# A change to a kernel

A Trainium2 kernel in raw Bass. Each change is traced through the code before it is run; then its result is given, and at the end why.

## The inputs

The reference program's inputs, by name, type and shape:

~~~text
L0_attn_x: float32 [16, 256, 128]
L0_attn_gamma: float32 [1, 1, 128]
L0_attn_beta: float32 [1, 1, 128]
L0_attn_w_qkv: float32 [128, 384]
L0_attn_w_out: float32 [128, 128]
L0_attn_b_out: float32 [128]
L0_ffn_gate_w: float32 [8, 128]
L0_ffn_w1: float32 [8, 128, 128]
L0_ffn_w2: float32 [8, 128, 128]
L0_ffn_w3: float32 [8, 128, 128]
L0_ffn_sw1: float32 [128, 128]
L0_ffn_sw2: float32 [128, 128]
L0_ffn_sw3: float32 [128, 128]
L0_ffn_expert_bias: float32 [8]
L1_attn_Wq: float32 [128, 1024]
L1_attn_Wk: float32 [128, 1024]
L1_attn_Wv: float32 [128, 1024]
L1_attn_Wo: float32 [1024, 128]
L1_attn_Kq: float32 [16, 64, 64]
L1_attn_Kk: float32 [16, 64, 64]
L1_ffn_Wqkv: float32 [6, 128, 3072]
L1_ffn_q_scale: float32 [6, 64]
L1_ffn_k_scale: float32 [6, 64]
L1_ffn_Wo: float32 [6, 1024, 128]
L1_ffn_ln_g: float32 [6, 128]
L1_ffn_ln_b: float32 [6, 128]
L1_ffn_W1: float32 [6, 128, 682]
L1_ffn_b1: float32 [6, 682]
L1_ffn_W2: float32 [6, 341, 128]
L1_ffn_b2: float32 [6, 128]
~~~

## The kernel

This version passes the check below. Parts that the changes do not touch are left out, as marked.

~~~python
from contextlib import ExitStack
import numpy as np
import concourse.bass as bass
from concourse import mybir
F32 = mybir.dt.float32
F32R = mybir.dt.float32r
BF16 = mybir.dt.bfloat16
I32 = mybir.dt.int32
ACT = mybir.ActivationFunctionType
ALU = mybir.AluOpType
AX = mybir.AxisListType
P = 128
D = 128
NBLK = 32
NSEQ = 16
SEQ = 256
H = 16
HD = 64
INNER = H * HD
PAIRS = H // 2
DEPTH = 6
WIN = 32
FH = 341
FT = [(0, 128), (128, 128), (256, 85)]
# ... lines 25 to 31 stand in the diff
def norm_stats(nc, ctx, X, tag, residual=None):
    def sb(name, shape):
        return ctx.enter_context(nc.sbuf_tensor(name + tag, shape, F32))
    mean = sb("mean", [P, NBLK])
    rstd = sb("rstd", [P, NBLK])
    with ExitStack() as inner:
        def sem(name):
            return inner.enter_context(nc.semaphore(name + tag))
        st = inner.enter_context(nc.sbuf_tensor("lst" + tag, [P, NBLK, 6], F32))
        mv = inner.enter_context(nc.sbuf_tensor("lmv" + tag, [P, NBLK, 2], F32))
# ... lines 42 to 48 stand in the diff
        powered = sem("powered")
        block = inner.enter_context(nc.Block())
        parts = [slice(0, NBLK // 2), slice(NBLK // 2, NBLK)]
        @block.vector
        def _(dve):
            dve.memset(half[:], -0.5).then_inc(half_set, 1)
            if residual is not None:
                for part in parts:
                    dve.tensor_tensor(X[:, part], X[:, part], residual[:, part], ALU.add).then_inc(with_residual, 1)
            for a, part in enumerate(parts):
                if residual is not None:
                    dve.wait_ge(with_residual, a + 1)
# ... lines 61 to 68 left out
                dve.tensor_scalar(ve[:, part], mv[:, part, 1], EPS_LN, None, ALU.add).then_inc(kept, 1)
                dve.tensor_copy(mean[:, part], mv[:, part, 0])
        @block.gpsimd
        def _(pool):
            pool.wait_ge(half_set, 1)
            for a, part in enumerate(parts):
                pool.wait_ge(kept, a + 1)
# ... lines 76 to 78 left out
def norm_stage(nc, X, tag, residual=None):
    with ExitStack() as ctx:
        mean, rstd = norm_stats(nc, ctx, X, tag, residual)
        applied = ctx.enter_context(nc.semaphore("applied" + tag))
        block = ctx.enter_context(nc.Block())
        @block.vector
        def _(dve):
            for b in range(NBLK):
                dve.tensor_scalar(X[:, b], X[:, b], mean[:, b:b + 1], rstd[:, b:b + 1],
                                  ALU.subtract, ALU.mult).then_inc(applied, 1)
def linear_stage(nc, X, c, w):
    with ExitStack() as ctx:
        def sb(name, shape, dt=F32):
            return ctx.enter_context(nc.sbuf_tensor(name, shape, dt))
        counters = []
        def sem(name):
            counters.append(ctx.enter_context(nc.semaphore(name)))
            return counters[-1]
        def psum(name):
            return ctx.enter_context(nc.psum_tensor(name, [P, 512], F32))
# ... lines 99 to 117 left out
        oT = sb("a_oT", [P, GS, SEQ])
        A = [psum("a_A0"), psum("a_A1")]
        K = [psum("a_K0"), psum("a_K1")]
        VB = [psum("a_V0"), psum("a_V1")]
        R = [psum("a_R0"), psum("a_R1")]
        loaded = ctx.enter_context(nc.semaphore("a_loaded"))
        normed = sem("a_normed")
# ... lines 125 to 143 left out
        def _(sp):
# ... lines 145 to 150 left out
            sp.dma_start(bout[:], w["b_out"].rearrange("(o d) -> o d", o=1).to_broadcast([P, D])).then_inc(loaded, 16)
# ... lines 152 to 271 left out
def expert_stage(nc, X, c, w):
    NE = 8
    with ExitStack() as ctx:
        def sb(name, shape, dt=F32):
            return ctx.enter_context(nc.sbuf_tensor(name, shape, dt))
        counters = []
        def sem(name):
            counters.append(ctx.enter_context(nc.semaphore(name)))
            return counters[-1]
        def psum(name):
            return ctx.enter_context(nc.psum_tensor(name, [P, 512], F32))
# ... lines 283 to 294 left out
        first = sb("e_first", [P, NBLK])
        one = sb("e_one", [P, 2, NBLK, NE])
# ... lines 297 to 323 left out
        mixed = sem("e_mixed")
# ... lines 325 to 490 left out
def feature_stage(nc, X, c, w):
    with ExitStack() as ctx:
        def sb(name, shape, dt=F32):
            return ctx.enter_context(nc.sbuf_tensor(name, shape, dt))
        counters = []
        def sem(name):
            counters.append(ctx.enter_context(nc.semaphore(name)))
            return counters[-1]
        def psum(name, n=512):
            return ctx.enter_context(nc.psum_tensor(name, [P, n], F32))
# ... lines 501 to 507 left out
        raw = sb("g_raw", [P, 2, 2, INNER])
# ... lines 509 to 513 left out
        V = sb("g_V", [P, 2, 2, H, HD + 1])
        qT = sb("g_qT", [P, 2, H, SEQ])
        kT = sb("g_kT", [P, 2, H, SEQ])
        at = sb("g_at", [P, 2, 3 * P])
# ... lines 518 to 520 left out
        oT = sb("g_oT", [P, PAIRS, SEQ])
        sco = [psum("g_sco0"), psum("g_sco1")]
        tur = psum("g_tur")
        wop = tur
        acc = [psum("g_acc0"), psum("g_acc1")]
        gen = psum("g_gen")
        trn = [psum("g_trn0"), psum("g_trn1")]
# ... lines 528 to 533 left out
        proj_drained = sem("g_proj_drained")
        turn_full = sem("g_turn_full")
        turn_kept = sem("g_turn_kept")
# ... lines 537 to 545 left out
        mixed = sem("g_mixed")
        z_kept = sem("g_z_kept")
        z_recip = sem("g_z_recip")
        head_out = sem("g_head_out")
# ... lines 550 to 567 left out
        def _(pe):
# ... lines 569 to 591 left out
            def scores(n, par, h, first):
                N = n * H + h
                if h == 0:
                    pe.wait_ge(turn_kept, count(n * F_TURN + F_TURN))
                    pe.wait_ge(proj_drained, count(n * F_PROJ + F_PROJ))
                if not (first and h < 2):
                    pe.wait_ge(masked, count(N - 1))
                s = sco[h % 2]
                pe.matmul(s[:, 0:SEQ], kT[:, par, h, 0:P], qT[:, par, h], start=True, stop=True)
                pe.matmul(s[:, SEQ:SEQ + P], kT[:, par, h, P:SEQ], qT[:, par, h, P:SEQ],
                          start=True, stop=True).then_inc(scored, 1)
            def mix(n, par, h, first=False):
                N = n * H + h
                pe.wait_ge(masked, count(N + 1))
                if h % 2 == 0 and not (first and h < 4):
                    pe.wait_ge(head_out, count(n * PAIRS + h // 2 - 1))
                a, o = at[:, h % 2], (h % 2) * 130
                bank = acc[h // 2 % 2]
                pe.matmul(bank[:, o:o + 65], a[:, 0:P], V[:, par, 0, h], start=True, stop=True)
                pe.matmul(bank[:, o + 65:o + 130], a[:, P:SEQ], V[:, par, 0, h], start=True, stop=False)
                pe.matmul(bank[:, o + 65:o + 130], a[:, SEQ:SEQ + P], V[:, par, 1, h],
                          start=False, stop=True).then_inc(mixed, 1)
# ... lines 614 to 714 left out
            def heads(n, par, first=False, ahead=2):
                for h in range(H):
                    if ahead >= 1:
                        project(n + 1, 1 - par, h)
                    if ahead >= 2:
                        project(n + 2, par, h - H)
                    if ahead >= 1:
                        exponentials(n + 1, h)
                    if ahead >= 2:
                        exponentials(n + 2, h - H)
                    if h in F_OUT_TURN_STEPS:
                        drain_out(n, F_OUT_TURN_STEPS.index(h))
                    if h + H in F_OUT_TURN_STEPS and not first:
                        drain_out(n - 1, F_OUT_TURN_STEPS.index(h + H))
# ... lines 729 to 746 left out
        def _(dve):
# ... lines 748 to 786 left out
            def mask(n, h, first):
                N = n * H + h
# ... lines 789 to 791 left out
                dve.tensor_tensor(at[:, h % 2], sco[h % 2][:, 0:3 * P], tri[:], ALU.mult).then_inc(masked, 1)
            def drain_pair(n, r, first=False):
                Q = n * PAIRS + r
                dve.wait_ge(mixed, count(n * H + 2 * r + 2))
# ... lines 796 to 804 left out
                dve.tensor_tensor(on[:, :, 2 * r:2 * r + 2].rearrange("p k h d -> p h k d"), a[:, :, :, 0:HD],
                                  zi.rearrange("p (h k) -> p h k", h=2)[:, :, :, None].to_broadcast([P, 2, 2, HD]),
                                  ALU.mult).then_inc(head_out, 1)
# ... lines 808 to 811 left out
            def heads(n, par, first=False, ahead=2):
                for h in range(H):
                    if (h - F_DRAIN_LAG) % 2 == 0:
                        if h >= F_DRAIN_LAG:
                            drain_pair(n, (h - F_DRAIN_LAG) // 2, first)
                        elif not first:
                            drain_pair(n - 1, PAIRS + (h - F_DRAIN_LAG) // 2)
# ... lines 819 to 829 left out
            dve.memset(V[:].rearrange("p a k h d -> p (a k h) d")[:, :, HD:HD + 1], 1.0).then_inc(ones_set, 1)
            dve.wait_ge(loaded, LOADED)
            for j in range(4):
# ... lines 833 to 835 left out
                dve.tensor_copy(to[:, :, a], sco[a][:].rearrange("p (r f) -> p r f", f=HD)).then_inc(fold_kept, 1)
# ... lines 837 to 895 left out
PROJ = 13
TURN = 8
NEWTON = 11
PROJ_ORDER = [(k, part, a) for k in range(2) for part in range(2) for a in range(2)] \
# ... lines 900 to 906 stand in the diff
LAST_STEP = 29
# ... lines 908 to 914 left out
SCORE_STEPS = (0, 8)
HIGHEST_STEPS = (4, 12)
# ... lines 917 to 923 stand in the diff
SPLIT_STEPS = (6, 8, 10)
ROWS = 16
def slot_index(n, slot, head=False, tail=False):
    if slot < 9:
        return n * PROJ + (slot if head else slot - 4 if slot < 5 else slot - 2)
    return (n + 1) * PROJ - 4 + (slot - 9 if tail else (5, 6, 11, 12)[slot - 9])
def slot_place(slot, head=False, tail=False):
    if slot < 9:
        return slot if head or slot < 5 else slot + 2
    return slot - 9 if tail else (5, 6, 11, 12)[slot - 9]
def slot_qkv(k, part):
    return 1 + PROJ_ORDER.index((k, part, 1))
# ... lines 936 to 942 stand in the diff
        counters = []
        def sem(name):
            counters.append(ctx.enter_context(nc.semaphore(name)))
            return counters[-1]
        wqkv_hi = sb("wqkv_hi", [P, 3 * INNER], F32R)
        wqkv_lo = sb("wqkv_lo", [P, 3 * INNER], F32R)
# ... lines 949 to 956 left out
        b2 = sb("b2", [P, D])
# ... lines 958 to 960 left out
        mask = sb("mask", [P, 512], BF16)
        identb = sb("identb", [P, P], BF16)
# ... lines 963 to 969 stand in the diff
        wqkv = spare[:, 0:3 * INNER]
# ... lines 971 to 973 left out
        rs = sb("rs", [P, 4 * H])
# ... lines 975 to 989 stand in the diff
            return ap if len(shape) == 1 else ap.rearrange("p (a n) -> p a n", a=shape[0])
        mask32 = within(0, 512)
        xs4 = within(0, 4, D)
        xn = within(512, 4, D)
# ... lines 994 to 1005 left out
        def psum(name, banks=1):
            shape = [P, 512] if banks == 1 else [P, banks, 512]
            return ctx.enter_context(nc.psum_tensor(name, shape, F32))
        sco = psum("sco", 2)
        acc = [psum("acc0"), psum("acc1")]
        wop = psum("wop")
        gen0 = psum("gen0")
        trn = psum("trn")
        aux = psum("aux")
        gate_ps, up_ps, out_ps = [sco[:, 0], sco[:, 1]], [acc[0][:], acc[1][:]], aux
# ... lines 1016 to 1018 left out
        const_in = ctx.enter_context(nc.semaphore("const_in"))
        wqkv_in = ctx.enter_context(nc.semaphore("wqkv_in"))
        attn_w_in = ctx.enter_context(nc.semaphore("attn_w_in"))
# ... lines 1022 to 1027 stand in the diff
        w1_high = sem("w1_high")
        w1_low = sem("w1_low")
# ... lines 1030 to 1034 left out
        proj_drained = sem("proj_drained")
        turn_full = sem("turn_full")
        turn_kept = sem("turn_kept")
# ... lines 1038 to 1046 left out
        lowered = sem("lowered")
        exped = sem("exped")
# ... lines 1049 to 1055 stand in the diff
        attn_added = sem("attn_added")
        f_staged = sem("f_staged")
# ... lines 1058 to 1077 left out
        def _(sp):
# ... lines 1079 to 1081 left out
            sp.dma_start(mask32, c["mask"]).then_inc(const_in, 16)
            def load_attn(l):
                sp.wait_ge(rotated, count(l * NSEQ * 4))
                sp.wait_ge(const_in, 32)
                sp.dma_start(wqkv, w["Wqkv"][bass.ds(l, 1)].rearrange("o d n -> (o d) n")).then_inc(wqkv_in, 16)
                sp.wait_ge(tables, count(l))
                sp.wait_ge(const_in, 32)
                sp.dma_start(qks[:, 0], w["q_scale"][bass.ds(l, 1)].to_broadcast([P, HD])).then_inc(attn_w_in, 16)
                sp.dma_start(qks[:, 1], w["k_scale"][bass.ds(l, 1)].to_broadcast([P, HD])).then_inc(attn_w_in, 16)
                sp.wait_ge(projected, count(l * NSEQ))
                sp.wait_ge(const_in, 32)
                sp.dma_start(wo[:], w["Wo"][bass.ds(l, 1)].rearrange("o (r p) n -> p (o r) n", p=P)).then_inc(attn_w_in, 16)
            def load_ffn(l):
                sp.wait_ge(f_added, count(l * 8))
                sp.wait_ge(const_in, 32)
                sp.dma_start(w1[:], w["W1"][bass.ds(l, 1)].rearrange("o d n -> (o d) n")).then_inc(ffn_w_in, 16)
                sp.dma_start(w2[:, 0:2], w["W2"][bass.ds(l, 1), 0:256].rearrange("o (r p) n -> p (o r) n", p=P)).then_inc(ffn_w_in, 16)
                sp.dma_start(w2[0:85, 2], w["W2"][bass.ds(l, 1), 256:FH].rearrange("o p n -> (o p) n")).then_inc(ffn_w_in, 16)
                sp.dma_start(b1[:], w["b1"][bass.ds(l, 1)].rearrange("o p t -> (o p) t")).then_inc(ffn_w_in, 16)
                sp.dma_start(lng[:], w["ln_g"][bass.ds(l, 1)].rearrange("o (p i) -> (o p) i", i=1)).then_inc(ffn_w_in, 16)
# ... lines 1102 to 1118 stand in the diff
                pe.matmul(to, a_hi, b_lo, start=True, stop=False)
                pe.matmul(to, a_lo, b_hi, start=False, stop=False)
                return pe.matmul(to, a_hi, b_hi, start=False, stop=True)
            def project(n, par, step, single=False, head=False, tail=False):
# ... lines 1123 to 1126 left out
                gen = gen_of(place, single)
                at = slot_index(n, slot, head, tail)
                pe.wait_ge(proj_drained, count(at if single or place < 2 else at - 1))
                if slot == 0:
                    pe.wait_ge(staged, count(n + 1))
                    for k in range(2):
                        t = pe.transpose(gen[:, k * P:(k + 1) * P], xs[:, k], c["ident"][:])
                else:
                    k, part, a = PROJ_ORDER[slot - 1]
                    at = part * INNER + a * 512
# ... lines 1137 to 1154 stand in the diff
                    pe.wait_ge(lowered, count(N))
                    for hp in range(2):
                        pe.matmul(sco[:, hp], identb[:], mask[:], start=True, stop=True)
                r = 4 * o + j
                for k in range(2):
                    for g in range(4):
                        q = k * P + g * WIN
                        back = 0 if q == 0 else WIN
                        at = (2 * j + k) * HD + WIN - back
# ... lines 1164 to 1192 stand in the diff
                    pe.wait_ge(head_out, count(4 * n + 4))
                    pe.wait_ge(attn_added, count(n))
                for r in range(PAIRS):
                    t = pe.matmul(wop[:, k * P:(k + 1) * P], oT[:, r, k * P:(k + 1) * P], wo[:, r],
                                  start=(r == 0), stop=(r == PAIRS - 1))
                if k == 1:
# ... lines 1199 to 1220 stand in the diff
                    pe.wait_ge(attn_w_in, (l + 1) * ATTN_W)
                    pe.wait_ge(wqkv_high, count(l + 1))
                    pe.wait_ge(wqkv_low, count(l + 1))
                project(n + 1, 1, step - STEPS, True)
                project(n, 0, step, True, head=True)
                turn_qk(n, 0, step)
            def attention(l):
# ... lines 1228 to 1234 stand in the diff
                heads(n + NSEQ - 2, 0, ahead=1)
                heads(n + NSEQ - 1, 1, ahead=0)
                for step in range(STEPS, LAST_STEP + 1):
                    attend(n + NSEQ - 1, 1, step, tail=True)
# ... lines 1239 to 1254 left out
            def f_hidden(m, t):
                at, rows = FT[t]
# ... lines 1257 to 1265 left out
                split_product(gate_ps[t % 2][0:rows, :], w1_hi[:, FH + at:FH + at + rows],
                              w1_lo[:, FH + at:FH + at + rows], xnT_hi[:], xnT_lo[:]).then_inc(f_gate, 1)
# ... lines 1268 to 1287 left out
            def layer(l, last):
                attention(l)
                pe.wait_ge(attn_added, count((l + 1) * NSEQ))
                pe.wait_ge(ffn_w_in, (l + 1) * FFN_W)
                pe.wait_ge(w1_high, count(l + 1))
                pe.wait_ge(w1_low, count(l + 1))
                f_in(8 * l)
                f_return(8 * l)
                f_norm(8 * l)
                if last:
                    with pe.Fori(0, 7) as g:
                        feed(l, g, True, False)
                    feed(l, 7, False, False)
                else:
                    for g in range(8):
                        feed(l, g, g < 7, True)
            pe.wait_ge(filled, count(FILLED))
# ... lines 1305 to 1311 left out
        def _(act):
            def project(n, par, step, single=False, first=False, head=False, tail=False):
# ... lines 1314 to 1316 left out
                gen = gen_of(slot_place(slot, head, tail), single)
                act.wait_ge(proj_full, count(slot_index(n, slot, head, tail) + 1))
                if slot == 0:
                    act.activation(xT_hi[0:64, par, 0:SEQ], gen[0:64, 0:SEQ], ACT.Copy)
                    act.activation(xT_hi[64:128, par, 1:SEQ + 1], gen[64:128, 0:SEQ], ACT.Copy).then_inc(x_high, 1)
                else:
# ... lines 1323 to 1360 stand in the diff
                cols = slice(piece * INNER, (piece + 1) * INNER)
                t = act.activation(wqkv_hi[:, cols], wqkv[:, cols], ACT.Copy)
                if piece == 2:
                    t.then_inc(wqkv_high, 1)
            def split_w1(l):
                act.wait_ge(ffn_w_in, (l + 1) * FFN_W)
                act.activation(w1_hi[:], w1[:], ACT.Copy).then_inc(w1_high, 1)
            def heads(n, par, first=False, ahead=2, split=None):
                for h in range(STEPS):
                    if not first:
                        attend(n - 1, h + STEPS)
                    attend(n, h)
                    if ahead >= 2:
# ... lines 1374 to 1387 stand in the diff
                heads(n, 0, first=True)
                with act.Fori(0, NSEQ // 2 - 2) as i:
# ... lines 1390 to 1426 left out
            def layer(l, last):
                act.preload_act_table(ACT.Exp)
                attention(l, last)
                act.preload_act_table(ACT.Gelu)
                act.wait_ge(attn_added, count((l + 1) * NSEQ))
                act.wait_ge(ffn_w_in, (l + 1) * FFN_W)
                f_shift(8 * l)
                f_affine(8 * l)
                if last:
                    with act.Fori(0, 7) as g:
                        feed(l, g, True, False)
                    feed(l, 7, False, False)
                else:
                    for g in range(8):
                        feed(l, g, g < 7, True)
            act.wait_ge(filled, count(DVE_FILLS))
            act.activation(xT_hi[64:128, :, 0], zero[64:128, 0:2], ACT.Copy)
            act.activation(xT_lo[64:128, :, 0], zero[64:128, 0:2], ACT.Copy).then_inc(filled, 1)
# ... lines 1445 to 1453 left out
        def _(dve):
            def heads_of(ap):
                return ap.rearrange("p (h d) -> p h d", d=HD)
            def reduce_sq(n, k, part, head):
                j = 2 * k + part
                dve.wait_ge(proj_drained, count(slot_index(n, slot_qkv(k, part), head) + 1))
# ... lines 1460 to 1471 left out
            def inverse(n):
                at = n * NEWTON
                dve.wait_ge(reduced, count(n * 4 + 4))
                dve.tensor_scalar(hx[:], ss[:], 1e-24, 0.5, ALU.max, ALU.mult).then_inc(newton, 1)
                dve.wait_ge(newton, count(at + 1))
                dve.tensor_scalar(seed[:].bitcast(I32), hx[:].bitcast(I32), 1, None,
                                  ALU.arith_shift_right).then_inc(newton, 1)
                dve.wait_ge(newton, count(at + 2))
# ... lines 1480 to 1482 left out
                for i in range(3):
                    dve.wait_ge(newton, count(at + 3 + 3 * i))
                    dve.tensor_tensor(na[:], rs[:], hx[:], ALU.mult).then_inc(newton, 1)
                    dve.wait_ge(newton, count(at + 4 + 3 * i))
                    dve.scalar_tensor_tensor(out=na[:], in0=na[:], scalar=-1.0, in1=rs[:],
                                             op0=ALU.mult, op1=ALU.mult).then_inc(newton, 1)
                    dve.wait_ge(newton, count(at + 5 + 3 * i))
                    dve.scalar_tensor_tensor(out=rs[:], in0=na[:], scalar=1.5, in1=rs[:],
                                             op0=ALU.add, op1=ALU.mult).then_inc(newton if i < 2 else inv_norm, 1)
            def project(n, par, step, head=False):
                if step == PROJ_STEPS[0]:
                    low_x(n, par)
                for j in range(4):
# ... lines 1496 to 1499 left out
                        cosine(n, par, k, part)
                    if step == ADD_STEPS[j]:
# ... lines 1502 to 1513 stand in the diff
                N = 2 * n + o
                dve.wait_ge(exped, count(N + 1))
# ... lines 1516 to 1536 stand in the diff
                dve.tensor_tensor(x, x, wop[:, 0:SEQ].rearrange("p (k d) -> p k d", k=2),
                                  ALU.add).then_inc(attn_added, 1)
# ... lines 1539 to 1557 stand in the diff
                    if ahead >= 1:
                        project(n + 1, 1 - par, h)
            def low_x(n, par):
# ... lines 1561 to 1563 left out
                dve.tensor_tensor(xT_lo[64:128, par, 1:SEQ + 1], gen0[64:128, 0:SEQ],
                                  xT_hi[64:128, par, 1:SEQ + 1].bitcast(F32), ALU.subtract).then_inc(proj_drained, 1)
            def make_tables(l):
                dve.wait_ge(attn_w_in, (l + 1) * ATTN_W)
# ... lines 1568 to 1578 left out
            def prepare(l, step):
                n = l * NSEQ
                project(n + 1, 1, step - STEPS)
                project(n, 0, step, head=True)
            def attention(l):
# ... lines 1584 to 1590 stand in the diff
                heads(l, NSEQ - 2, 0, ahead=1)
                heads(l, NSEQ - 1, 1, ahead=0)
                for step in range(STEPS, LAST_STEP + 1):
                    attend(n + NSEQ - 1, step, l, NSEQ - 1)
# ... lines 1595 to 1645 left out
            def layer(l, last):
                attention(l)
                dve.wait_ge(ffn_w_in, (l + 1) * FFN_W)
                f_stat(8 * l)
                f_normal(8 * l)
                f_low_part(8 * l)
                if last:
                    with dve.Fori(0, 7) as g:
                        feed(l, g, True, False)
                    feed(l, 7, False, False)
                else:
                    for g in range(8):
                        feed(l, g, g < 7, True)
                        if g == 0:
                            make_tables(l + 1)
            dve.memset(half[:], -0.5).then_inc(filled, 1)
# ... lines 1662 to 1668 stand in the diff
            make_tables(0)
            for step in range(FIRST_STEP, STEPS):
                prepare(0, step)
            dve.wait_ge(x_kept, 16)
            if DEPTH > 1:
                with dve.Fori(0, DEPTH - 1) as l:
                    layer(l, last=False)
            layer(DEPTH - 1, last=True)
        @block.gpsimd
        def _(pool):
            def sine(n, par, k, part, first, head):
                j = n * 4 + 2 * k + part
                pool.wait_ge(proj_drained, count(slot_index(n, slot_qkv(k, part), head) + 1))
# ... lines 1682 to 1689 left out
            def scale(n, par, k, part):
# ... lines 1691 to 1694 left out
                at = (2 * k + part) * H
                pool.tensor_tensor(x, x, rs[:, at:at + H][:, :, None].to_broadcast([P, H, HD]),
                                   ALU.mult).then_inc(rotated, 1)
            def stage(l, s):
                if isinstance(s, int):
                    if s > 0:
                        pool.wait_ge(proj_full, count(slot_index(l * NSEQ + s - 1, 0, head=s == 1) + 1))
                    pool.tensor_tensor(xs[:], X[:, 2 * s:2 * s + 2], zero[:, None, :].to_broadcast([P, 2, D]),
                                       ALU.add).then_inc(staged, 1)
                else:
                    pool.wait_ge(proj_full, count(slot_index(l * NSEQ + s - 1, 0) + 1))
# ... lines 1706 to 1715 left out
            def normalise(n, o):
                N = 2 * n + o
                pool.wait_ge(recips, count(N + 1))
                pool.tensor_tensor(E[:, o], E[:, o], rden[:, o][:, :, None].to_broadcast([P, ROWS, HD]),
                                   ALU.mult).then_inc(normed, 1)
            def attend(n, step):
                for o in range(2):
                    if step == NORM_STEPS[o]:
                        normalise(n, o)
            def heads(l, s, par, first=False, ahead=2):
                for h in range(STEPS):
                    if not first:
                        attend(l * NSEQ + s - 1, h + STEPS)
                    attend(l * NSEQ + s, h)
                    if ahead >= 2:
                        project(l, s + 2, par, h - STEPS)
                    if ahead >= 1:
                        project(l, s + 1, 1 - par, h)
# ... lines 1734 to 1742 left out
            def f_stage(l, g):
# ... lines 1744 to 1746 left out
                if isinstance(g, int):
                    pool.tensor_tensor(xs4, x, zero[:, None, :].to_broadcast([P, 4, D]), ALU.add).then_inc(f_staged, 1)
# ... lines 1749 to 1752 left out
                pool.tensor_tensor(x, x, b2[:, None, :].to_broadcast([P, 4, D]), ALU.add).then_inc(f_bias, 1)
# ... lines 1754 to 1760 left out
            def layer(l, last):
# ... lines 1762 to 1774 left out
                pool.wait_ge(ffn_w_in, (l + 1) * FFN_W)
# ... lines 1776 to 1784 left out
            pool.wait_ge(filled, count(FILLED))
# ... lines 1786 to 1793 left out
def network(nc, c, w, out):
    with ExitStack() as ctx:
        X = ctx.enter_context(nc.sbuf_tensor("X", [P, NBLK, D], F32))
        ident = ctx.enter_context(nc.sbuf_tensor("ident", [P, P], F32))
        x_in = ctx.enter_context(nc.semaphore("x_in"))
        x_out = ctx.enter_context(nc.semaphore("x_out"))
        with nc.Block() as block:
            @block.sync
            def _(sp):
# ... lines 1803 to 1805 left out
                sp.dma_start(ident[:], c["ident"]).then_inc(x_in, 16)
                sp.wait_ge(x_in, 16 * (NSEQ + 1))
        c = dict(c, ident=ident)
        def part(prefix):
            return {k[len(prefix):]: v for k, v in w.items() if k.startswith(prefix)}
        linear_stage(nc, X, c, part("L0_attn_"))
        norm_stage(nc, X, "_n0")
        expert_stage(nc, X, c, part("L0_ffn_"))
        norm_stage(nc, X, "_n1")
# ... lines 1815 to 1823 stand in the diff
                for s in range(NSEQ):
                    sp.dma_start(out[s].rearrange("(k p) d -> p k d", p=P),
                                 X[:, 2 * s:2 * s + 2, :]).then_inc(x_out, 16)
                sp.wait_ge(x_out, 16 * NSEQ)
def shape_constants():
    f = np.float32
    half = np.arange(0, HD, 2, dtype=f)
# ... lines 1831 to 1833 left out
    base = (half + f(0.4 * HD)) / f(1.4 * HD)
# ... lines 1835 to 1837 left out
    for part, s in enumerate((scale, f(1.0) / scale)):
# ... lines 1839 to 1844 left out
    mask = np.stack([near & ((j >= WIN) | (g > 0)), near], 1)
    mask = np.tile(np.where(mask, f(0.0), f(NEG)).reshape(P, 2 * HD), (1, 4))
    j = np.arange(P)[None, :]
    upper = (i <= j).astype(f)
    return {
# ... lines 1850 to 1854 left out
        "rank8": np.tile(np.arange(8, 0, -1, dtype=f), (P, 1)),
    }
def laid_out(inputs):
    a = {k: np.asarray(v) for k, v in inputs.items()}
    turn = {"L0_ffn_gate_w": (1, 0), "L0_ffn_sw1": (1, 0), "L0_ffn_sw2": (1, 0), "L0_ffn_sw3": (1, 0),
            "L0_ffn_w1": (2, 0, 1), "L0_ffn_w2": (2, 0, 1), "L0_ffn_w3": (2, 0, 1)}
    for k, axes in turn.items():
# ... lines 1862 to 1867 stand in the diff
        for t, (at, rows) in enumerate(FT):
            tiles[:, :rows, 3 * side + t] = b1[:, FH * side + at:FH * side + at + rows]
    a["L1_ffn_b1"] = tiles
    return {k: np.ascontiguousarray(v) for k, v in a.items()}
# ... lines 1872 to 1885 left out
~~~

## The check

Each version is built for the chip and then run in the instruction-level simulator with its race detector on. The run must end, and the outputs must be finite and agree with the reference within bounds. A version can fail by a data race, a semaphore race, a deadlock, NaN or inf, wrong values, a read of memory that it has not written, or a refusal by the build. The simulator fills memory that was never written with NaN and refuses most reads of bytes that still belong to an earlier tile.

## Change 1, to the kernel above

~~~diff
--- before.py
+++ after.py
@@ -25,7 +25,7 @@
 EPS_LN = 1e-5
 NEG = -1.0e30
 MAGIC = float(np.array([0x5EF759DF], np.uint32).view(np.float32)[0])
-DVE_FILLS = 7
+DVE_FILLS = 8
 FILLED = DVE_FILLS + 1
 def count(n):
     return n + 1
@@ -42,7 +42,7 @@
         ve = inner.enter_context(nc.sbuf_tensor("lve" + tag, [P, NBLK], F32))
         half = inner.enter_context(nc.sbuf_tensor("lhalf" + tag, [P, NBLK], F32))
         half_set = sem("half_set")
-        with_residual = sem("with_residual")
+        with_residual = None if residual is None else sem("with_residual")
         stats = sem("stats")
         means = sem("means")
         kept = sem("kept")
@@ -900,7 +900,7 @@
     + [(0, 2, 0), (1, 2, 0), (0, 2, 1), (1, 2, 1)]
 PROJ_STEPS = (-15, -14, -13, -12, -11, -9, -8, -7, -6, 5, 6, 13, 14)
 TURN_ORDER = [(0, 0, 0), (0, 1, 0), (1, 0, 0), (1, 1, 0), (0, 0, 1), (0, 1, 1), (1, 0, 1), (1, 1, 1)]
-TURN_STEPS = (4, 5, 7, 9, 10, 12, 13, 15)
+TURN_STEPS = (4, 5, 7, 9, 12, 13, 14, 15)
 TURNED_FOR = (4, 8)
 STEPS = 16
 FIRST_STEP = -16
@@ -917,7 +917,7 @@
 EXP_STEPS = (5, 13)
 TOTAL_STEPS = (7, 15)
 NORM_STEPS = (9, 17)
-SCATTER_STEPS = (10, 18)
+FLIP_STEPS = (10, 18)
 MIX_STEPS = (14, 22)
 DRAIN_STEPS = (16, 24)
 OUT_STEPS = (27, 28)
@@ -936,7 +936,7 @@
 def beside_feed(g, t):
     at = FIRST_STEP + 5 * (g - 1) + (0, 1, 3)[t]
     return () if g == 0 else range(min(at, STEPS), min(at + (1, 2, 2)[t], STEPS))
-def deep_stage(nc, X, c, w, kept, qT):
+def deep_stage(nc, X, c, w, kept, raw):
     with ExitStack() as ctx:
         def sb(name, shape, dt=F32):
             return ctx.enter_context(nc.sbuf_tensor(name, shape, dt))
@@ -963,7 +963,6 @@
         xs = sb("xs", [P, 2, D])
         xT_hi = sb("xT_hi", [P, 2, SEQ + 1], F32R)
         xT_lo = sb("xT_lo", [P, 2, SEQ + 1], F32R)
-        raw = sb("raw", [P, 2, 2, 2, INNER])
         spare = sb("spare", [P, 4 * INNER])
         t2 = spare[:, 0:2 * INNER].rearrange("p (a n) -> p a n", a=2)
         sq = spare[:, 2 * INNER:4 * INNER].rearrange("p (a n) -> p a n", a=2)
@@ -975,15 +974,17 @@
         na = sb("na", [P, 4 * H])
         magic = sb("magic", [P, 4 * H])
         half = sb("half", [P, 4])
-        V = sb("V", [P, 2, 2, INNER])
-        kT = sb("kT", [P, 2, PAIRS, SEQ])
+        V = sb("V", [P, 2, INNER])
+        Vw = sb("Vw", [P, 2, 2, 4, INNER // 2])
+        qT = sb("qT", [P, PAIRS, SEQ])
+        kT = sb("kT", [P, PAIRS, SEQ])
         mx = sb("mx", [P, ROWS])
         den = sb("den", [P, 2, ROWS])
         rden = sb("rden", [P, 2, ROWS])
-        prT = sb("prT", [P, 2, ROWS, P + WIN])
+        E = sb("E", [P, 2, ROWS, HD])
         room = sb("room", [P, 4096])
         oT = room[:, 0:PAIRS * SEQ].rearrange("p (r t) -> p r t", t=SEQ)
-        E = room[:, PAIRS * SEQ:4096].rearrange("p (o s j) -> p o s j", o=2, s=ROWS)
+        prT = room[:, PAIRS * SEQ:4096].rearrange("p (o s t) -> p o s t", o=2, t=P)
         def within(start, *shape):
             size = int(np.prod(shape))
             ap = room[:, start:start + size]
@@ -1022,6 +1023,7 @@
         ffn_w_in = ctx.enter_context(nc.semaphore("ffn_w_in"))
         x_kept = ctx.enter_context(nc.semaphore("x_kept"))
         x_back = ctx.enter_context(nc.semaphore("x_back"))
+        v_moved = [ctx.enter_context(nc.semaphore("v_moved0")), ctx.enter_context(nc.semaphore("v_moved1"))]
         filled = sem("filled")
         wqkv_high = sem("wqkv_high")
         wqkv_low = sem("wqkv_low")
@@ -1049,7 +1051,8 @@
         totalled = sem("totalled")
         recips = sem("recips")
         normed = sem("normed")
-        scattered = sem("scattered")
+        p_turned = sem("p_turned")
+        p_kept = sem("p_kept")
         mixed = sem("mixed")
         head_out = sem("head_out")
         projected = sem("projected")
@@ -1102,17 +1105,35 @@
                 sp.dma_start(lnb[:], w["ln_b"][bass.ds(l, 1)].rearrange("o (p i) -> (o p) i", i=1)).then_inc(ffn_w_in, 16)
                 sp.dma_start(b2[:], w["b2"][bass.ds(l, 1)].to_broadcast([P, D])).then_inc(ffn_w_in, 16)
             sp.dma_start(kept, X[:].rearrange("p b d -> p (b d)")).then_inc(x_kept, 16)
-            load_attn(0)
-            load_ffn(0)
+            def move_v(n, par, tail=False):
+                sp.wait_ge(proj_drained, count(slot_index(n, PROJ - 1, False, tail) + 1))
+                for hp in range(2):
+                    v = V[:, :, hp * 512:hp * 512 + 512]
+                    own, back = 64 * hp + WIN, 64 * hp
+                    for g in range(4):
+                        sp.dma_start(Vw[own:own + WIN, par, :, g], v[g * WIN:g * WIN + WIN]).then_inc(v_moved[par], 16)
+                    for g in range(1, 4):
+                        sp.dma_start(Vw[back:back + WIN, par, :, g], v[g * WIN - WIN:g * WIN]).then_inc(v_moved[par], 16)
+                    sp.dma_start(Vw[back:back + WIN, par, 1, 0], v[P - WIN:P, 0]).then_inc(v_moved[par], 16)
+            def layer(l):
+                load_attn(l)
+                move_v(l * NSEQ, 0)
+                load_ffn(l)
+                move_v(l * NSEQ + 1, 1)
+                with sp.Fori(1, NSEQ // 2 - 1) as i:
+                    move_v(l * NSEQ + 2 * i, 0)
+                    move_v(l * NSEQ + 2 * i + 1, 1)
+                move_v(l * NSEQ + NSEQ - 2, 0)
+                move_v(l * NSEQ + NSEQ - 1, 1, True)
+            layer(0)
             if DEPTH > 1:
                 with sp.Fori(1, DEPTH) as l:
-                    load_attn(l)
-                    load_ffn(l)
+                    layer(l)
             sp.wait_ge(attn_added, count(DEPTH * NSEQ))
             sp.wait_ge(x_kept, 16)
-            sp.dma_start(qT[:].rearrange("p a r t -> p (a r t)"), kept).then_inc(x_back, 16)
+            sp.dma_start(raw[:, 0].rearrange("p k a n -> p (k a n)"), kept).then_inc(x_back, 16)
             sp.wait_ge(x_back, 16)
-        WQKV, ATTN_W, FFN_W = 16, 48, 112
+        WQKV, ATTN_W, FFN_W, V_MOVES = 16, 48, 112, 256
         @block.tensor
         def _(pe):
             def split_product(to, a_hi, a_lo, b_hi, b_lo):
@@ -1137,18 +1158,20 @@
                     t = split_product(gen[:], xT_hi[:, par, k * P:(k + 1) * P], xT_lo[:, par, k * P:(k + 1) * P],
                                       wqkv_hi[:, at:at + 512], wqkv_lo[:, at:at + 512])
                 t.then_inc(proj_full, 1)
-            def turn_qk(n, par, step):
+            def turn_qk(n, par, step, among=False):
                 if step not in TURN_STEPS:
                     return
                 slot = TURN_STEPS.index(step)
                 k, part, a = TURN_ORDER[slot]
                 pe.wait_ge(turn_kept, count(n * TURN + slot))
+                if among:
+                    pe.wait_ge(p_kept, count(4 * n - 4 + (0 if slot < 4 else 2)))
                 pe.wait_ge(rotated, count(n * 4 + 2 * k + part + 1))
                 for r in range(4):
                     at = (4 * a + r) * P
                     t = pe.transpose(trn[:, r * P:(r + 1) * P], raw[:, par, k, part, at:at + P], c["ident"][:])
                 t.then_inc(turn_full, 1)
-            def scores(n, par, o, j):
+            def scores(n, o, j):
                 N = 2 * n + o
                 if j == 0:
                     pe.wait_ge(turn_kept, count(n * TURN + TURNED_FOR[o]))
@@ -1164,29 +1187,39 @@
                         for hp in range(2):
                             lo = 64 * hp
                             t = pe.matmul(sco[g * WIN:g * WIN + WIN, hp, at:at + back + WIN],
-                                          qT[lo:lo + 64, par, r, q:q + WIN], kT[lo:lo + 64, par, r, q - back:q + WIN],
+                                          qT[lo:lo + 64, r, q:q + WIN], kT[lo:lo + 64, r, q - back:q + WIN],
                                           start=False, stop=True, skip_group_check=True)
                 if j == 3:
                     t.then_inc(scored, 1)
-            def mix(n, par, o, j, first, tail):
+            def turn_p(n, o, jj, tail):
                 N = 2 * n + o
-                b = j // 2
-                if j == 0:
-                    pe.wait_ge(scattered, count(N + 1))
-                    pe.wait_ge(proj_drained, count(slot_index(n, PROJ - 1, False, tail) + 1))
-                if j % 2 == 0 and not (first and o == 0):
-                    pe.wait_ge(head_out, count(2 * N + b - 1))
-                base = SEQ * (j % 2)
+                if jj == 0:
+                    pe.wait_ge(normed, count(N + 1))
+                pe.wait_ge(p_kept, count(2 * N + jj))
+                pe.wait_ge(turn_kept, count((n + 1) * TURN + (0 if tail else 4 if o == 0 else TURN)))
+                e = E[:, o].rearrange("p (h s) j -> p s h j", h=2)
+                for i in range(4):
+                    t = pe.transpose(trn[:, i * P:(i + 1) * P], e[:, 4 * jj + i], c["ident"][:])
+                t.then_inc(p_turned, 1)
+            def mix(n, par, o, jj, first, tail):
+                N = 2 * n + o
+                if jj == 0:
+                    pe.wait_ge(v_moved[par], (n - par) * (V_MOVES // 2) + V_MOVES)
+                    if not (first and o == 0):
+                        pe.wait_ge(head_out, count(2 * N))
+                pe.wait_ge(p_kept, count(2 * N + jj + 1))
                 for k in range(2):
-                    for hp in range(2):
-                        lo, h, s = 64 * hp, 8 * o + 2 * j + hp, 8 * hp + 2 * j + k
-                        if k == 0:
-                            t = pe.matmul(acc[b][lo:lo + 64, base:base + P + WIN], V[:, par, 0, h * HD:(h + 1) * HD],
-                                          prT[:, o, s, :], start=True, stop=True)
-                        else:
-                            t = pe.matmul(acc[b][lo:lo + 64, base + P:base + SEQ], V[:, par, 1, h * HD:(h + 1) * HD],
-                                          prT[:, o, s, 0:P], start=False, stop=True, skip_group_check=True)
-                if j % 2 == 1:
+                    for g in range(4):
+                        at = jj * SEQ + k * P + g * WIN
+                        for jp in range(2):
+                            j = 2 * jj + jp
+                            for hp in range(2):
+                                lo = 64 * hp
+                                t = pe.matmul(acc[hp][64 * jp:64 * jp + 64, at:at + WIN],
+                                              Vw[lo:lo + 64, par, k, g, (4 * o + j) * HD:(4 * o + j + 1) * HD],
+                                              prT[lo:lo + 64, o, 2 * j + k, g * WIN:g * WIN + WIN],
+                                              start=True, stop=True, skip_group_check=True)
+                if jj == 1:
                     t.then_inc(mixed, 1)
             def out_product(n, k):
                 if k == 0:
@@ -1199,22 +1232,24 @@
                     t.then_inc(projected, 1)
             def attend(n, par, step, first=False, tail=False):
                 for o in range(2):
-                    if 0 <= step - MIX_STEPS[o] < 4:
+                    if 0 <= step - FLIP_STEPS[o] < 2:
+                        turn_p(n, o, step - FLIP_STEPS[o], tail)
+                    if 0 <= step - MIX_STEPS[o] < 2:
                         mix(n, par, o, step - MIX_STEPS[o], first, tail)
                     if 0 <= step - SCORE_STEPS[o] < 4:
-                        scores(n, par, o, step - SCORE_STEPS[o])
+                        scores(n, o, step - SCORE_STEPS[o])
                 if step in OUT_STEPS:
                     out_product(n, OUT_STEPS.index(step))
-            def heads(n, par, first=False, second=False, ahead=2):
+            def heads(n, par, first=False, ahead=2):
                 for h in range(STEPS):
                     if not first:
-                        attend(n - 1, 1 - par, h + STEPS, second)
+                        attend(n - 1, 1 - par, h + STEPS)
                     attend(n, par, h, first, ahead == 0)
                     if ahead >= 2:
                         project(n + 2, par, h - STEPS)
                     if ahead >= 1:
                         project(n + 1, 1 - par, h, tail=ahead == 1)
-                        turn_qk(n + 1, 1 - par, h)
+                        turn_qk(n + 1, 1 - par, h, among=True)
             def prepare(l, step):
                 n = l * NSEQ
                 if step == FIRST_STEP:
@@ -1228,7 +1263,7 @@
                 pe.wait_ge(f_added, count(l * 8))
                 n = l * NSEQ
                 heads(n, 0, first=True)
-                heads(n + 1, 1, second=True)
+                heads(n + 1, 1)
                 with pe.Fori(1, NSEQ // 2 - 1) as i:
                     heads(n + 2 * i, 0)
                     heads(n + 2 * i + 1, 1)
@@ -1323,38 +1358,45 @@
                     k, part, a = PROJ_ORDER[slot - 1]
                     cols = slice(a * 512, a * 512 + 512)
                     if part == 2:
-                        act.activation(V[:, par, k, cols], gen[:], ACT.Copy).then_inc(proj_drained, 1)
+                        if slot == 9 and not first:
+                            act.wait_ge(v_moved[1 - par], (n - 1 + par) * (V_MOVES // 2) + V_MOVES * par)
+                        act.activation(V[:, k, cols], gen[:], ACT.Copy).then_inc(proj_drained, 1)
                     else:
                         act.activation(raw[:, par, k, part, cols], gen[:], ACT.Copy)
                         if a == 0 and not (first and k == 0):
                             act.wait_ge(reduced, count(n * 4 + 2 * k + part - 1))
                         act.activation(sq[:, part, cols], gen[:], ACT.Square).then_inc(proj_drained, 1)
-            def keep_turn(n, par, step):
+            def keep_turn(n, step):
                 if step not in TURN_STEPS:
                     return
                 slot = TURN_STEPS.index(step)
                 k, part, a = TURN_ORDER[slot]
                 act.wait_ge(turn_full, count(n * TURN + slot + 1))
-                act.activation((qT, kT)[part][:, par, 4 * a:4 * a + 4, k * P:(k + 1) * P],
+                act.activation((qT, kT)[part][:, 4 * a:4 * a + 4, k * P:(k + 1) * P],
                                trn[:].rearrange("p (r t) -> p r t", t=P), ACT.Copy).then_inc(turn_kept, 1)
             def exps(n, o):
                 N = 2 * n + o
                 act.wait_ge(lowered, count(N + 1))
                 e = E[:, o].rearrange("p s j -> p (s j)")
                 act.activation(e, e, ACT.Exp).then_inc(exped, 1)
-            def drain_mix(n, o, b):
-                act.wait_ge(mixed, count(4 * n + 2 * o + b + 1))
-                if o == 0 and b == 0:
+            def keep_p(n, o, jj):
+                act.wait_ge(p_turned, count(4 * n + 2 * o + jj + 1))
+                act.activation(prT[:, o, 4 * jj:4 * jj + 4].rearrange("p s t -> p (s t)"), trn[:],
+                               ACT.Copy).then_inc(p_kept, 1)
+            def drain_mix(n, o, hp):
+                act.wait_ge(mixed, count(2 * n + o + 1))
+                if o == 0 and hp == 0:
                     act.wait_ge(projected, count(n))
-                r = 4 * o + 2 * b
-                act.activation(oT[:, r:r + 2, :].rearrange("p r t -> p (r t)"), acc[b][:], ACT.Copy).then_inc(head_out, 1)
+                r = 4 * o + 2 * hp
+                act.activation(oT[:, r:r + 2, :].rearrange("p r t -> p (r t)"), acc[hp][:], ACT.Copy).then_inc(head_out, 1)
             def attend(n, step):
                 for o in range(2):
                     if step == EXP_STEPS[o]:
                         exps(n, o)
-                    for b in range(2):
-                        if step == DRAIN_STEPS[o] + 2 * b:
-                            drain_mix(n, o, b)
+                    if 0 <= step - FLIP_STEPS[o] < 2:
+                        keep_p(n, o, step - FLIP_STEPS[o])
+                    if 0 <= step - DRAIN_STEPS[o] < 2:
+                        drain_mix(n, o, step - DRAIN_STEPS[o])
             def split_wqkv(l, piece):
                 if piece == 0:
                     act.wait_ge(wqkv_in, (l + 1) * WQKV)
@@ -1374,14 +1416,14 @@
                         project(n + 2, par, h - STEPS)
                     if ahead >= 1:
                         project(n + 1, 1 - par, h, tail=ahead == 1)
-                        keep_turn(n + 1, 1 - par, h)
+                        keep_turn(n + 1, h)
                     if ahead == 0 and split is not None and h in SPLIT_STEPS:
                         split_wqkv(split, SPLIT_STEPS.index(h))
             def prepare(l, step, first=False):
                 n = l * NSEQ
                 project(n + 1, 1, step - STEPS, True)
                 project(n, 0, step, True, first, head=True)
-                keep_turn(n, 0, step)
+                keep_turn(n, step)
             def attention(l, last):
                 act.wait_ge(f_added, count(l * 8))
                 n = l * NSEQ
@@ -1502,12 +1544,14 @@
                         add_parts(n, par, k, part)
                 if step == NEWTON_STEP:
                     inverse(n)
-            def highest(n, o):
+            def highest(n, o, first):
                 N = 2 * n + o
                 dve.wait_ge(scored, count(N + 1))
                 s = sco[:].rearrange("p b (c j) -> p (b c) j", j=HD)
                 dve.tensor_reduce(mx[:], s, AX.X, ALU.max).then_inc(maxed, 1)
                 dve.wait_ge(maxed, count(N + 1))
+                if not (first and o == 0):
+                    dve.wait_ge(p_turned, count(2 * N - 2))
                 dve.tensor_tensor(E[:, o], s, mx[:][:, :, None].to_broadcast([P, ROWS, HD]),
                                   ALU.subtract).then_inc(lowered, 1)
             def totals(n, o):
@@ -1516,21 +1560,6 @@
                 dve.tensor_reduce(den[:, o], E[:, o], AX.X, ALU.add).then_inc(totalled, 1)
                 dve.wait_ge(totalled, count(N + 1))
                 dve.reciprocal(rden[:, o], den[:, o]).then_inc(recips, 1)
-            def scatter(n, o, b, first):
-                N = 2 * n + o
-                if b == 1:
-                    dve.wait_ge(normed, count(N + 1))
-                    if not first:
-                        dve.wait_ge(mixed, count(2 * N - 2))
-                    for g in range(4):
-                        q = slice(g * WIN, g * WIN + WIN)
-                        dve.transpose(prT[q, o, :, q], E[q, o, :, WIN:2 * WIN])
-                else:
-                    for g in range(1, 4):
-                        q, before = slice(g * WIN, g * WIN + WIN), slice(g * WIN - WIN, g * WIN)
-                        dve.transpose(prT[before, o, :, q], E[q, o, :, 0:WIN])
-                    dve.transpose(prT[P - WIN:P, o, 0:ROWS:2, P:P + WIN],
-                                  E[0:WIN, o, 1:ROWS:2, 0:WIN]).then_inc(scattered, 1)
             def add_attn(n, l, s):
                 dve.wait_ge(projected, count(n + 1))
                 x = X[:, bass.ds(2 * s, 2), :]
@@ -1539,19 +1568,16 @@
             def attend(n, step, l, s, first=False):
                 for o in range(2):
                     if step == HIGHEST_STEPS[o]:
-                        highest(n, o)
+                        highest(n, o, first)
                     if step == TOTAL_STEPS[o]:
                         totals(n, o)
-                    for b in range(2):
-                        if step == SCATTER_STEPS[o] + 1 - b:
-                            scatter(n, o, b, first)
                 if step == LAST_STEP:
                     add_attn(n, l, s)
-            def heads(l, s, par, first=False, second=False, ahead=2):
+            def heads(l, s, par, first=False, ahead=2):
                 n = l * NSEQ + s
                 for h in range(STEPS):
                     if not first:
-                        attend(n - 1, h + STEPS, l, s - 1, second)
+                        attend(n - 1, h + STEPS, l, s - 1)
                     attend(n, h, l, s, first)
                     if ahead >= 2:
                         project(n + 2, par, h - STEPS)
@@ -1584,7 +1610,7 @@
                 dve.wait_ge(f_added, count(l * 8))
                 n = l * NSEQ
                 heads(l, 0, 0, first=True)
-                heads(l, 1, 1, second=True)
+                heads(l, 1, 1)
                 with dve.Fori(1, NSEQ // 2 - 1) as i:
                     heads(l, 2 * i, 0)
                     heads(l, 2 * i + 1, 1)
@@ -1662,7 +1688,8 @@
             dve.memset(xT4[64:128, :, 0:1], 0.0).then_inc(filled, 1)
             dve.memset(zero[:], 0.0).then_inc(filled, 1)
             dve.memset(magic[:], MAGIC).then_inc(filled, 1)
-            dve.memset(prT[:], 0.0).then_inc(filled, 1)
+            for hp in range(2):
+                dve.memset(Vw[64 * hp:64 * hp + WIN, :, 0, 0], 0.0).then_inc(filled, 1)
             dve.wait_ge(const_in, 32)
             dve.tensor_copy(mask[:], mask32).then_inc(filled, 1)
             dve.tensor_copy(identb[:], c["ident"][:]).then_inc(filled, 1)
@@ -1815,9 +1842,9 @@
         feature_stage(nc, X, c, part("L1_attn_"))
         norm_stage(nc, X, "_n2")
         kept = nc.dram_tensor("x_before_deep", (P, NBLK * D), F32).ap()
-        qT = ctx.enter_context(nc.sbuf_tensor("qT", [P, 2, PAIRS, SEQ], F32))
-        deep_stage(nc, X, c, part("L1_ffn_"), kept, qT)
-        norm_stage(nc, X, "_n3", residual=qT[:].rearrange("p a r t -> p (a r t)").rearrange("p (b d) -> p b d", d=D))
+        raw = ctx.enter_context(nc.sbuf_tensor("raw", [P, 2, 2, 2, INNER], F32))
+        deep_stage(nc, X, c, part("L1_ffn_"), kept, raw)
+        norm_stage(nc, X, "_n3", residual=raw[:, 0].rearrange("p k a n -> p (k a n)").rearrange("p (b d) -> p b d", d=D))
         with nc.Block() as block:
             @block.sync
             def _(sp):
@@ -1862,6 +1889,10 @@
         a[k] = a[k].transpose(axes)
     a["L1_attn_WqT"] = a.pop("L1_attn_Wq").T
     a["L1_attn_WkT"] = a.pop("L1_attn_Wk").T
+    v = a["L1_ffn_Wqkv"][:, :, 2 * INNER:].reshape(DEPTH, D, PAIRS, 2, HD).transpose(0, 1, 3, 2, 4)
+    a["L1_ffn_Wqkv"] = np.concatenate([a["L1_ffn_Wqkv"][:, :, :2 * INNER], v.reshape(DEPTH, D, INNER)], 2)
+    o = a["L1_ffn_Wo"].reshape(DEPTH, 2, 2, 2, 2, HD, D).transpose(0, 1, 4, 2, 3, 5, 6)
+    a["L1_ffn_Wo"] = o.reshape(DEPTH, INNER, D)
     b1 = a["L1_ffn_b1"]
     tiles = np.zeros((DEPTH, P, 6), b1.dtype)
     for side in range(2):
~~~

### Trace

1. Hunks, in order.
- `DVE_FILLS` 7 to 8.
- `with_residual` is made only with a residual.
- `TURN_STEPS` is now (4,5,7,9,12,13,14,15).
- `SCATTER_STEPS` becomes `FLIP_STEPS` (10,18).
- `deep_stage` takes `raw` and no longer `qT`.
- `V`, `qT` and `kT` lose their parity dimension. `Vw` is new, `E` has its own tensor, and `prT` moves into `room`.
- Semaphores `v_moved[0..1]`, `p_turned` and `p_kept` are new; `scattered` goes.
- SP gets `move_v` and `layer`.
- PE gets `turn_p`, a new `mix` and an `among` wait.
- ACT gets a `v_moved` wait at slot 9, plus `keep_p` and a new `drain_mix`.
- DVE loses `scatter`, and `highest` waits on `p_turned`.
- Fills: the `prT` memset gives way to two `Vw` memsets.
- `network` gives `raw[:, 0]` as the residual.
- The host permutes the V columns and `Wo` rows.

2. Fill count. One increment goes and `for hp in range(2)` adds two, so 7 - 1 + 2 = 8, which agrees with `DVE_FILLS = 8`. The memsets write partitions 0..31 and 64..95 at k=0, g=0. `move_v` writes the back rows for g=1..3, and for g=0 only at k=1, so the zeros stay. Every byte of `Vw` that a K=64 matmul reads is written.

3. Space. Old bytes per partition: qT 16384, raw 32768, V 16384, kT 16384, prT 20480, together 102400. New: raw 32768, V 8192, Vw 32768, qT 8192, kT 8192, E 8192, together 98304. It shrinks. `prT` in `room` has 2048 floats = 2 x 8 x 128, so s is 8, and the indices `4 * jj + 3` and `2 * j + k` reach 7. `raw[:, 0]` has 2*2*1024 = 4096 floats = 32*128.

4. Size of the moves. Per hp, `move_v` issues 4 + 3 + 1 = 8 DMAs, and two hp make 16. At 16 each that is 256 = `V_MOVES`. After moves 0, 2, 4 `v_moved[0]` stands at 256, 512, 768; after moves 1, 3 `v_moved[1]` stands at 256, 512.

5. The wait of `mix`: `(n - par) * (V_MOVES // 2) + V_MOVES`. n=0 gives 256, n=1 gives 256, n=2 gives 512, n=15 gives 14*128+256 = 2048. These are the full totals of moves n, so the wait is right if moves n+2 are not yet in flight.

6. Does ACT wait for the previous move before it overwrites the single `V`? The line is `act.wait_ge(v_moved[1 - par], (n - 1 + par) * (V_MOVES // 2) + V_MOVES * par)`.
- n=0, par=0: `first` is meant to skip it in the first prepare. The caller is left out, but even unskipped it would ask for -128.
- n=1, par=1: `v_moved[0]` must reach (1-1+1)*128 + 256 = 384. Move 0 brings 256. Only move 2 brings more.
- n=2, par=0: `v_moved[1]` must reach 1*128 = 128, half of move 1.
- n=3, par=1: `v_moved[0]` must reach 3*128+256 = 640, yet moves 0 and 2 give 512.
- n=16, par=0: 15*128 = 1920, yet the eight odd moves give 2048.
The odd trips ask half a move too much, and the even trips half a move too little.

7. Can move 2 come before ACT passes slot 9 of n=1? ACT reaches that slot in `heads(n, 0, first=True)`, where `project(n + 1, 1 - par, h, ...)` runs with n+1=1, par=1 and h=5, since `PROJ_STEPS[9]` is 5. ACT's own `first` defaults to False in that printed call, so the wait is taken. SP's move 2 starts with `sp.wait_ge(proj_drained, count(slot_index(2, 12) + 1))`. `slot_index(2, 12)` is 3*13 - 4 + 12 = 47, so it needs count(48) = 49. ACT must write slots 9..12 of n=1 and then those of n=2 to supply those increments, and all of them stand behind the blocked wait in ACT's own stream. The slot-0 increment of DVE's `low_x` does not replace them.

8. Could another increment fill the missing 128? The two `v_moved` semaphores are incremented only by the three `dma_start` lines of `move_v`. SP itself is at move 1 by then, whose wait needs `slot_index(1, 12)` = 2*13-4+12 = 34, count(35) = 36, again beyond ACT's block; and move 1 increments the other semaphore. So the cycle is closed: ACT waits on `v_moved[0]`, SP waits on `proj_drained`, and `proj_drained` waits on ACT. Lines 1314 to 1316 at the head of ACT's `project` are left out. The printed uses of `n`, `par` and `slot` fit their plain meaning, as `slot_index(n, slot, head, tail)` is called with them.

9. Does anything fail earlier? Move 0 waits count(22), with `slot_index(0, 12)` = 21. ACT supplies index 21 before it handles the V slots of n=1: places 5, 6, 11 and 12 of the block are those of n=0, taken in the prepare. `load_ffn(0)` follows it on SP, and PE and DVE need it only after attention. Nothing blocks there.

10. `trn` sharing. `turn_p(0, 0, 0)` at step 10 waits for `turn_kept` count(12); the turns of n=1 at steps 4, 5, 7 and 9 supply 8+4 = 12. `turn_qk(1)` slot 4 at step 12 waits for `p_kept` count(2), given by the flips at 10 and 11. o=1 flips at 18 and 19, next heads steps 2 and 3, after turn 15. The next block's slot 0 at step 4 asks count(4n-4) with all four kept. This order has no cycle. `E` reuse: `p_turned` count(2N-2) covers both flips of N-2.

11. Reuse of `Vw`. Move n+2 has no direct wait on `mix(n)`. The slot-12 projection of n+2 is issued on PE at heads(n+1) step 14, after `mix(n, o=1)` at steps 22 and 23, that is 6 and 7. The Trainium skill's TensorE page states that matmuls complete in program order, so `proj_full`, then `proj_drained`, then the DMA closes this.

12. Operands and layout. The `mix` outputs are 64 partitions starting at 0 or 64, 32 columns, K=64 at 0 or 64 for both operands. Column 256*jj in `acc[hp]` lands in r = 4o+2hp+jj, partition half jp, for head 8o+4jj+2jp+hp; `Wo` goes (o,jj,jp,hp) to (o,hp,jj,jp), which agrees. `drain_mix` waits `mixed` count(2n+o+1) and gives 4 `head_out` per n, matching `out_product`.

13. Weighing. The too-small wait on even trips could let ACT overwrite `V` while DMAs still read it, a possible data or semaphore race. It is first met at n=2, behind the n=1 wait of 384. That earlier wait can never be met on any schedule, since the semaphore stops at 256. The forecast is that ACT stalls in layer 0 at slot 9 of sequence 1, and SP, PE, DVE and GpSimd stall after it.

Verdict before the run: it deadlocks (chance of passing: 4 in 100).

### Result

The version was refused by the build.

~~~text
AssertionError: matmul: the stationary operand (lhsT) lowers to [[2048, 128], [512, 2], [1, 64]], which must be a [K, M] pattern with exactly one free dimension (got 3 dims including the partition dim); slice or rearrange lhsT so its free dims merge (the compiler back end: "RHS AP can only have one free dimension")
  line 1265, in attention: heads(n, 0, first=True)
  line 1247, in heads: attend(n, par, h, first, ahead == 0)
  line 1236, in attend: turn_p(n, o, step - FLIP_STEPS[o], tail)
  line 1202, in turn_p: t = pe.transpose(trn[:, i * P:(i + 1) * P], e[:, 4 * jj + i], c["ident"][:])
~~~

## Trying a fix

The message refuses the stationary operand in `turn_p`. `E[:, o]` keeps its 16 rows in (h s) order, so `e[:, 4 * jj + i]` takes rows s and s + 8. These lie 8 * 64 = 512 elements apart, hence `[512, 2], [1, 64]`, two free dimensions that cannot merge. The new `turn_p` sets it off. A repair must place both 64-column rows side by side. `highest` can store them as (s h), since the exponent, sums, reciprocals and scaling work row by row. That needs no copy, and the output partition stays 64h + j. The patch also mends the separate ACT wait of step 6. Slot 9 of n needs move n - 1 complete, a total of (n + par) * 128: 256, 256, 512 for n = 1, 2, 3.

~~~diff
--- before.py
+++ after.py
@@ -1198,7 +1198,7 @@
                 pe.wait_ge(p_kept, count(2 * N + jj))
                 pe.wait_ge(turn_kept, count((n + 1) * TURN + (0 if tail else 4 if o == 0 else TURN)))
-                e = E[:, o].rearrange("p (h s) j -> p s h j", h=2)
+                e = E[:, o].rearrange("p s j -> p (s j)")
                 for i in range(4):
-                    t = pe.transpose(trn[:, i * P:(i + 1) * P], e[:, 4 * jj + i], c["ident"][:])
+                    t = pe.transpose(trn[:, i * P:(i + 1) * P], e[:, (4 * jj + i) * P:(4 * jj + i + 1) * P], c["ident"][:])
                 t.then_inc(p_turned, 1)
             def mix(n, par, o, jj, first, tail):
@@ -1360,5 +1360,5 @@
                     if part == 2:
                         if slot == 9 and not first:
-                            act.wait_ge(v_moved[1 - par], (n - 1 + par) * (V_MOVES // 2) + V_MOVES * par)
+                            act.wait_ge(v_moved[1 - par], (n + par) * (V_MOVES // 2))
                         act.activation(V[:, k, cols], gen[:], ACT.Copy).then_inc(proj_drained, 1)
                     else:
@@ -1553,5 +1553,7 @@
                 if not (first and o == 0):
                     dve.wait_ge(p_turned, count(2 * N - 2))
-                dve.tensor_tensor(E[:, o], s, mx[:][:, :, None].to_broadcast([P, ROWS, HD]),
+                dve.tensor_tensor(E[:, o].rearrange("p (s h) j -> p h s j", h=2),
+                                  s.rearrange("p (h s) j -> p h s j", h=2),
+                                  mx[:].rearrange("p (h s) -> p h s", h=2)[:, :, :, None].to_broadcast([P, 2, ROWS // 2, HD]),
                                   ALU.subtract).then_inc(lowered, 1)
             def totals(n, o):
~~~

Each `turn_p` operand becomes 128 adjacent elements, so its pattern has one free dimension. The subtraction uses three free dimensions, as `drain_pair` does, and rows stay paired with their maxima and sums. No space is added. The ACT wait now equals whole moves, including 2048 at n = 16, which should remove the predicted stall and the early overwrite of `V`. The remaining risk is a later build rule or race in the new `mix` or moves, which the refusal hid. Chance of passing: 80 in 100.

The patched version passed the check.

The run confirms the patched version as a whole in the check; it was not run on a chip. The build accepts the row order of `E`, and the run ends without a race, a stall or a wrong value. The patch cures the fault and gives up no part of the change. The sentence that a repair must place both 64-column rows side by side is too strict: two transposes of 64 columns each would also have one free dimension apiece, which was not tried. The layout and the ACT wait were mended together, so no run tested the wait alone, and none showed the stall of step 6.

## Why change 1 failed

The rule that decides the case comes from the message: a stationary operand may have one free dimension, so two free dimensions must merge. They merge here only if the outer step is 64 elements, the length of the inner run. A regrouping by `rearrange` cannot bring rows together that lie apart. With the 64 elements of each row adjacent, as in `E`, both rows pass in one operand only if they are stored side by side, which the order of the writes in `highest` now does. Before the change no TensorE instruction took `E` as its operand: `scatter` moved it on VectorE, and `turn_qk` passed one contiguous run of `raw`.

A second fault was never reached, and it rests on counts: a wait must ask for no more than the increments that can come before it, and for a DMA no less than the full total. The Trainium skill's DMA page states that only the full count means that the data has landed. For move n - 1 that total is `(n + par) * (V_MOVES // 2)`. Before the change no DMA read `V`, so ACT needed no such wait.

On a chip. The build refuses this version, so no program exists and nothing reaches a chip.

The trace in hindsight. Step 12 was incomplete. Under "Operands and layout" it checked the operands of `mix`, its output order against `Wo`, and `drain_mix`, but not the operands of `turn_p`, and step 10 treated `turn_p` only as a matter of waits. No step wrote out `e[:, 4 * jj + i]`, so it was taken as legal, while `turn_qk` beside it passes one contiguous `at:at + P`.

The deadlock of steps 6 to 8 recounts correctly, but no run showed it, because the build stopped first. The patched version asks for whole moves, so the too-small wait on even trips is gone as well. Step 13 and the verdict are wrong about the result: they forecast a stall in the run, but a refusal by the build comes before any wait.

To carry over. When a change adds a TensorE transpose or matmul whose stationary operand is a rearranged and indexed view, write out its [step, count] pairs and check that the free dims merge into one before tracing any semaphore.
